# A change to a kernel

A Trainium2 kernel in raw Bass. Each change is traced through the code before it is run; then its result is given, and at the end why.

## The inputs

The reference program's inputs, by name, type and shape:

~~~text
x: float32 [2, 1024, 256]
ctx_1024: float32 [2, 64, 256]
L0_attn_W_in: float32 [256, 64]
L0_attn_b_in: float32 [64]
L0_attn_W_gate: float32 [256, 256]
L0_attn_b_gate: float32 [256]
L0_attn_W_out: float32 [256, 256]
L0_attn_b_out: float32 [256]
L0_attn_A: float32 [64, 64]
L0_attn_Bm: float32 [64, 64]
L0_attn_C: float32 [256, 64]
L0_attn_D: float32 [256, 64]
L0_xattn_Wq: float32 [256, 256]
L0_xattn_bq: float32 [256]
L0_xattn_Wk: float32 [256, 256]
L0_xattn_bk: float32 [256]
L0_xattn_Wv: float32 [256, 256]
L0_xattn_bv: float32 [256]
L0_xattn_Wo: float32 [256, 256]
L0_xattn_bo: float32 [256]
L0_ffn_Wr: float32 [256, 8]
L0_ffn_br: float32 [8]
L0_ffn_W_up: float32 [4, 256, 682]
L0_ffn_b_up: float32 [4, 682]
L0_ffn_W_down: float32 [8, 682, 256]
L0_ffn_b_down: float32 [8, 256]
~~~

## The kernel

This version passes the check below. Parts that the changes do not touch are left out, as marked.

~~~python
from contextlib import ExitStack
import concourse.bass as bass
from concourse import mybir
def decoder_block(
    nc, x, ctx, w_in, b_in, w_gate, b_gate, w_out, b_out, a_mat, b_mat, c_mat, d_mat,
    wq, bq, wk, bk, wv, bv, wo, bo, wr, br, w_up, b_up, w_down, b_down, out,
):
    F32, F32R, BF16 = mybir.dt.float32, mybir.dt.float32r, mybir.dt.bfloat16
    F16 = mybir.dt.float16
    I32, U32 = mybir.dt.int32, mybir.dt.uint32
    ALU, ACT, AX = mybir.AluOpType, mybir.ActivationFunctionType, mybir.AxisListType
    B, T, D = x.shape
    P = 128
    KC = D // P
    TOK = B * T
    L = 8
    CH = T // L
    NT = TOK // P
    NB = 4
    BLK = TOK // NB
    TPB = BLK // P
    NS = w_in.shape[1]
    SE = ctx.shape[1]
    DK = 16
    HD = D // DK
    PR = HD // 2
    E = wr.shape[1]
    TOP = TOK // E
    NG = w_up.shape[0]
# ... lines 30 to 32 left out
    FP = FC * P
    FR = F - (FC - 1) * P
    assert 3 * FR + 2 == P
    RW = D + E
# ... lines 37 to 46 left out
    SOFTMAX_AT = (slice(0, NT - TPB), slice(NT - TPB, NT))
    es = ExitStack()
    with es:
# ... lines 50 to 54 left out
        def place(name, shape, dt, at=None):
# ... lines 56 to 59 left out
            if at is None:
                at = top[0]
# ... lines 62 to 68 left out
        ident = place("ident", [P, P], F32)
# ... lines 70 to 110 left out
        br_all = place("br_all", [P, E], F32)
# ... lines 112 to 120 left out
        lgt = place("lgt", [P, NT, E], F32)
        X = place("X", [P, NT, RW], F32)
# ... lines 123 to 189 left out
        idx = place("idx", [P, NT], I32)
        XG = place("XG", [P, NT, RW], F32)
        FTH = place("FTH", [P, 4, KC, TOP], F32R, offset_of["X"])
        FTL = place("FTL", [P, 4, KC, TOP], F32R, end_of["FTH"])
# ... lines 194 to 200 left out
        WUH = place("WUH", [P, 2, KC, FP], F32R)
        WUL = place("WUL", [P, 2, KC, FP], F32R)
# ... lines 203 to 237 left out
        gt = place("gt", [P, E, NT], BF16)
# ... lines 239 to 251 left out
        bank = [es.enter_context(nc.psum_tensor(f"bank{k}", [P, 512], F32)) for k in range(8)]
# ... lines 253 to 255 left out
        def sem(name):
            return es.enter_context(nc.semaphore(name))
# ... lines 258 to 261 left out
        def batch_of(g, later):
            t = g - LAG["lg"] - later
            return t // TPB if 0 <= t < NT and t % TPB == TPB - 1 else None
# ... lines 265 to 275 left out
        def product(name, k):
            turn_of[name] = (k, uses[k])
            uses[k] += 1
# ... lines 279 to 330 left out
        for g in UNITS:
            n = block_of(g, "x1t")
            if n is not None:
# ... lines 334 to 342 left out
            for half in range(2):
                if live(g, "sc"):
                    t = g - LAG["sc"]
                    product(("sc", t // TPB, 2 * (t % TPB) + half), 4 + half)
# ... lines 347 to 353 stand in the diff
                    product(("nmt", block_of(g, "nmt")), 0)
                if half == 0 and live(g, "pv"):
                    product(("pv", g - LAG["pv"]), 7)
            for c in range(KC):
                if block_of(g - c, "q") is not None:
# ... lines 359 to 372 left out
        product("idx", 7)
        FPAIRS = FC // 2
        expert_steps = [("gt", 0)]
        for e in range(E):
# ... lines 377 to 379 left out
            if 0 < e < E - 1:
                expert_steps.append(("gt", e + 1))
            expert_steps.append(("up", e, 1))
            if e == 0:
                expert_steps.append(("gt", 1))
            expert_steps.append(("up", e, 2))
        expert_steps.append(("dn", E - 1))
        UP_BANKS = (0, 1, 2, 7)
        for step in expert_steps:
            if step[0] == "up":
                product(step, UP_BANKS[(step[1] * FPAIRS + step[2]) % len(UP_BANKS)])
            if step[0] == "gt":
                product(step, 5 + step[1] % 2)
            if step[0] == "dn":
                for h in range(2):
                    product(step + (h,), 3 + h)
        for q in range(NT // 2):
            product(("sum", q), (5, 6, 0, 1, 2, 7)[q % 6])
        def bank_of(name):
            return bank[turn_of[name][0]]
        def wait_filled(eng, name):
            k, u = turn_of[name]
            eng.wait_ge(filled[k], u + 1)
        def wait_moved(eng, name):
            k, u = turn_of[name]
            eng.wait_ge(moved[k], u + 1)
# ... lines 406 to 409 left out
        def phase2_over(eng):
            wait_moved(eng, ("lgt", NB - 1))
        def sem_filled(name):
            return filled[turn_of[name][0]]
        def sem_moved(name):
            return moved[turn_of[name][0]]
# ... lines 416 to 418 left out
        x_in = [sem(f"x_in{n}") for n in range(NB)]
# ... lines 420 to 422 left out
        kv_in, bias1_in, bias2_in = sem("kv_in"), sem("bias1_in"), sem("bias2_in")
# ... lines 424 to 447 left out
        lm_made, ex_made, s2_made, routed_made = [
            sem(n) for n in ("lm_made", "ex_made", "s2_made", "routed_made")]
        routed_out, summed_out = sem("routed_out"), sem("summed_out")
        cand_made, cnt_act, rest_made = sem("cand_made"), sem("cnt_act"), sem("rest_made")
# ... lines 452 to 457 stand in the diff
        wu_hi, wu_lo_pool, wu_lo_dve = sem("wu_hi"), sem("wu_lo_pool"), sem("wu_lo_dve")
        wd_hi, wd_lo, wd_lo_dve = sem("wd_hi"), sem("wd_lo"), sem("wd_lo_dve")
        fth_made = sem("fth_made")
        mid_made, mh_made = sem("mid_made"), sem("mh_made")
# ... lines 462 to 477 left out
        def _(sp):
# ... lines 479 to 487 left out
            with nc.allow_non_contiguous_dma(reason="short bias columns"):
# ... lines 489 to 496 left out
                sp.dma_start(bv_all[:], bv.rearrange("(a n) -> a n", a=1).to_broadcast([P, D])).then_inc(kv_in, 16)
# ... lines 498 to 500 left out
            with nc.allow_non_contiguous_dma(reason="short bias columns"):
                sp.dma_start(bo_all[:], bo.rearrange("(a n) -> a n", a=1).to_broadcast([P, D]))\
                    .then_inc(bias2_in, 16)
                sp.dma_start(br_all[:], br.rearrange("(a n) -> a n", a=1).to_broadcast([P, E]))\
                    .then_inc(bias2_in, 16)
                sp.dma_start(wr_s[:, :, 0:E], wr.rearrange("(c p) n -> p c n", p=P)).then_inc(bias2_in, 16)
                full = (FC - 1) * P
                for g in range(NG):
                    sp.dma_start(b_up_c[:, g, 0:FC - 1], b_up[g, 0:full].rearrange("(c p) -> p c", p=P))\
                        .then_inc(bias2_in, 16)
                for k in range(3):
                    sp.dma_start(b_up_c[FR * k:FR * k + FR, :, FC - 1], b_up[:, full:F].rearrange("g p -> p g"))\
                        .then_inc(bias2_in, 16)
# ... lines 514 to 598 left out
        def _(pool):
# ... lines 600 to 608 left out
            pool.tensor_copy(mx_s[NS:P, NS:P], ident[NS:P, NS:P]).then_inc(mx_made, 1)
# ... lines 610 to 662 left out
            for c in range(KC):
                wait_moved(pool, ("kt", c))
                for b in range(B):
                    pool.tensor_tensor(
                        KM[:, b, c], kt_s[:, c, b * SE:(b + 1) * SE].unsqueeze(1).to_broadcast([P, HD // KC, SE]),
                        mask_hi3[:].unsqueeze(2).to_broadcast([P, HD // KC, SE]), ALU.mult).then_inc(km_made, 1)
# ... lines 669 to 671 left out
            pool.tensor_tensor(kl_s[:], kf_s[:], kh_s[:].bitcast(F32), ALU.subtract).then_inc(kl_made, 1)
            pool.wait_ge(kl_made, 1)
            def scale(k, width=1, shifted=True):
                at = slice(k, k + width)
                pool.wait_ge(ln_var, k + width)
                link(pool.tensor_scalar(var_eps[:, at].unsqueeze(2), mean_var[:, at, 1:2], EPS, None, ALU.add))
                pool.tensor_tensor(rstd[:, at], var_eps[:, at], neg_half[:, 0:width], ALU.pow).then_inc(ln_pool, 1)
# ... lines 679 to 683 left out
            for g in UNITS:
# ... lines 685 to 687 left out
                if n is not None:
                    if n == 0:
                        pool.wait_ge(bias2_in, 16 * (6 + NG))
# ... lines 691 to 694 left out
                if live(g, "z2"):
# ... lines 696 to 698 left out
                    if t < BY_POOL:
                        pool.tensor_scalar(X[:, t, 0:D], X[:, t, 0:D], mean_var[:, k, 0:1], rstd[:, k:k + 1],
                                           ALU.subtract, ALU.mult).then_inc(ln2_out, 1)
# ... lines 702 to 707 left out
            def down_low(e):
# ... lines 709 to 713 left out
                pool.tensor_tensor(WDL[:, e % 3, 0:FC - 1], WDR[:, e % 2, 0:FC - 1],
                                   WDH[:, e % 3, 0:FC - 1].bitcast(F32), ALU.subtract)
                pool.wait_ge(wd_masked, e + 1)
                pool.tensor_tensor(WDL[:, e % 3, FC - 1], last, WDH[:, e % 3, FC - 1].bitcast(F32), ALU.add)\
# ... lines 718 to 721 left out
            down_low(1)
            wait_moved(pool, "idx")
            pool.wait_ge(routed_out, 16 * B)
            pool.wait_ge(summed_out, 16 * B)
# ... lines 726 to 732 stand in the diff
                    pool.wait_ge(scattered[e - 1], 32)
                for h in range(2):
                    wait_moved(pool, ("dn", e, h))
                    pool.indirect_dma_start(
                        summed, bass.IndirectOffsetOnAxis(ap=idx[:, 2 * e + h:2 * e + h + 1].bitcast(U32), axis=0),
                        OUT[:, (2 * e + h) % 4, :], None, compute_op=ALU.add).then_inc(scattered[e], 16)
                if e + 3 < LOW_BY_DVE:
                    down_low(e + 3)
                if e == 2:
                    pool.iota(row_id[:], pattern=[[1, NT], [NT, P]], base=0, channel_multiplier=0).then_inc(rows_ready, 1)
                    pool.tensor_copy(own_row[:], idx[:, NT - 2:NT]).then_inc(rows_ready, 1)
                    pool.tensor_copy(ident_r[:], ident[:]).then_inc(rows_ready, 1)
            def lower_half(q):
                pool.wait_ge(yh_made, q + 1)
                pool.tensor_tensor(YL[:, q], Y[:, 2 * (BY_PE + q):2 * (BY_PE + q) + 2, :].rearrange("p t d -> p (t d)"),
                                   YH[:, q].bitcast(F32), ALU.subtract).then_inc(yl_made, 1)
# ... lines 749 to 755 left out
        def _(act):
# ... lines 757 to 764 left out
            def whole(w, src, arrived):
                act.wait_ge(arrived, 16)
                act.activation(w[0][:], src[:], ACT.Copy).then_inc(w_hi, 1)
            whole(WIN, win_s, win_in)
            def x_high(n):
                for c in range(KC):
                    wait_filled(act, ("xt", n, c))
                    act.activation(XH[:, n, c], bank_of(("xt", n, c))[:], ACT.Copy).then_inc(xh_made, 1)
            x_high(0)
            for n in range(NB):
# ... lines 775 to 779 left out
                act.activation(HU[NS:P, n * BLK:(n + 1) * BLK], bank_of(("u", n))[NS:P, :], ACT.Identity,
                               bias=b_in_c[NS:P, :]).then_inc(sem_moved(("u", n)), 1)
                m = POWERS[n]
                wait_filled(act, ("tw", m))
                act.activation(TW[:, n + 1, :], bank[5][0:NS, 0:NS], ACT.Copy).then_inc(moved[5], 1)
# ... lines 785 to 787 left out
            def gate_out(g):
                n, c = g // 2, g % 2
                wait_filled(act, ("gate", g))
                act.activation(G[:, n, c], bank_of(("gate", g))[:], ACT.Sigmoid,
                               bias=b_gate_c[:, c:c + 1]).then_inc(sem_moved(("gate", g)), 1)
            for i in range(L):
                if POWER_AT.get(i, 256) < 256:
                    m = POWER_AT[i]
                    wait_filled(act, ("tw", m))
                    act.activation(TW[:, 4 + i, :], bank[5][0:NS, 0:NS], ACT.Copy).then_inc(moved[5], 1)
                if i == 0:
                    act.wait_ge(bias1_in, 16 * 3)
                if i == 1:
                    wait_filled(act, "cd")
                    act.activation(cdt_s[:], bank[0][:, 0:D], ACT.Copy).then_inc(moved[0], 1)
                    wait_filled(act, "ctx")
                    for c in range(KC):
                        got = bank[1][:, c * P:(c + 1) * P].rearrange("p (b s) -> p b s", b=B)
                        last = act.activation(ctd_s[:, c], got.unsqueeze(2).to_broadcast([P, B, 2, SE]), ACT.Copy)
                    last.then_inc(moved[1], 1)
                if i == 4:
                    wait_filled(act, "w1")
                    act.activation(W1[:], bank[3][:, 0:D], ACT.Copy).then_inc(moved[3], 1)
# ... lines 811 to 815 left out
            for k in range(len(LEVELS)):
# ... lines 817 to 824 left out
                if k == 2:
                    wait_moved(act, ("kt", 0))
                    wait_moved(act, ("kt", 1))
                    got = kt_s[:].rearrange("p c (b s) -> p c b s", b=B)
# ... lines 829 to 831 left out
                if k == 3:
                    act.wait_ge(kf_made, 2)
                    act.activation(kh_s[:], kf_s[:], ACT.Copy).then_inc(kh_made, 1)
# ... lines 835 to 856 left out
            for g in UNITS:
# ... lines 858 to 869 left out
                for half in range(2):
# ... lines 871 to 873 left out
                    if half == 0 and block_of(g, "nmt") is not None:
# ... lines 875 to 884 left out
                        act.activation(QS[KQ:P, n % 2, 0, :], bank[0][0:32, :], ACT.Copy).then_inc(qm_made, 1)
                        act.activation(NMT[0:32, n % 2, :], bank[0][0:32, :], ACT.Copy).then_inc(moved[0], 1)
# ... lines 887 to 898 left out
                if live(g, "att"):
# ... lines 900 to 903 left out
                    act.activation(ATH[:, t % 2], bank_of(("att", t))[:, 0:D], ACT.Copy).then_inc(ath_made, 1)
                n = batch_of(g, 0)
                if n is not None:
                    wait_filled(act, ("lg", n))
                    if n:
                        wait_filled(act, ("lgt", n - 1))
                    act.activation(LGT[:], bank_of(("lg", n))[:, 0:P], ACT.Copy).then_inc(sem_moved(("lg", n)), 1)
                if live(g, "x2t"):
# ... lines 912 to 915 left out
                    act.activation(X2T[:, t % TPB, :], bank_of(("x2t", t))[:, 0:D], ACT.Copy)\
                        .then_inc(sem_moved(("x2t", t)), 1)
# ... lines 918 to 922 left out
            act.activation(X[:, :, D:RW], S2[:], ACT.Copy).then_inc(routed_made, 1)
# ... lines 924 to 934 left out
            def up_high(g, part=None):
# ... lines 936 to 941 left out
                if part is None:
                    act.activation(WUH[:, g % 2], WUR[:, g % 2], ACT.Copy).then_inc(wu_hi, 1)
# ... lines 944 to 947 left out
            def tokens_spread(part):
                at = slice(part * NT // 2, (part + 1) * NT // 2)
# ... lines 950 to 968 left out
            def middle_high(e, p):
# ... lines 970 to 981 left out
                if p < FPAIRS - 1:
                    act.activation(MH[:, e % 4, 2 * p:2 * p + 2], mid, ACT.Copy).then_inc(mh_made, 1)
                else:
                    act.activation(MH[:, e % 4, FC - 2], mid[:, 0], ACT.Copy)
                    act.activation(MH[:, e % 4, FC - 1], mid[:, 1], ACT.Identity, bias=stack_one[:, 0:1],
                                   scale=stack_sign[:, 0:1]).then_inc(mh_made, 1)
# ... lines 988 to 998 stand in the diff
                        down_high(e + 1)
                    if step[2] == 1 and e % GS == 0 and 2 <= e // GS + 1 < NG:
                        up_high(e // GS + 1)
            for h in range(2):
                wait_filled(act, ("dn", E - 1, h))
                act.activation(OUTH[:, h], bank[3 + h][:, 0:D], ACT.Copy, scale=XG[:, NT - 2 + h, D + E - 1:D + E])\
                    .then_inc(outh_made, 1)
            for q in range(UNITS_BY_PE):
                act.wait_ge(y_in[BY_PE + q], 16)
                act.activation(YH[:, q], Y[:, 2 * (BY_PE + q):2 * (BY_PE + q) + 2, :].rearrange("p t d -> p (t d)"),
                               ACT.Copy).then_inc(yh_made, 1)
# ... lines 1010 to 1012 left out
        def _(pe):
            order = [0] * 8
            def turn(name):
                k, u = turn_of[name]
                assert order[k] == u, name
                order[k] += 1
                if u:
                    pe.wait_ge(moved[k], u)
                return bank[k]
# ... lines 1022 to 1049 left out
            def x_transposed(n):
                pe.wait_ge(x_in[n], 16)
                for c in range(KC):
# ... lines 1053 to 1055 left out
                    last.then_inc(sem_filled(("xt", n, c)), 1)
# ... lines 1057 to 1060 left out
            for n in range(NB):
                if n + 1 < NB:
                    x_transposed(n + 1)
                if n == 0:
                    pe.wait_ge(ab_in, 48)
                    o = turn("ab")
                    pe.transpose(o[0:NS, 0:P], ab_s[:, :], ident[:]).then_inc(filled[3], 1)
# ... lines 1068 to 1074 left out
                ]).then_inc(sem_filled(("u", n)), 1)
# ... lines 1076 to 1096 left out
            def gate_half(g, half):
# ... lines 1098 to 1103 left out
                if half == 1:
                    last.then_inc(sem_filled(("gate", g)), 1)
            for i in range(L):
                o = turn(("step", i))
                if i:
                    wait_moved(pe, ("step", i - 1))
                pe.matmul(o[0:NS, 0:B * CH], ab_s[:], hu4[:, :, i, :], start=True, stop=True)\
                    .then_inc(sem_filled(("step", i)), 1)
# ... lines 1112 to 1161 left out
            def state_output(n):
# ... lines 1163 to 1165 left out
                for c in range(KC):
                    o = turn(("y", n, c))
                    pe.matmul(o[:, :], W1[:, c * P:(c + 1) * P], HU[:, n * BLK:(n + 1) * BLK], start=True, stop=True)\
                        .then_inc(sem_filled(("y", n, c)), 1)
# ... lines 1170 to 1173 left out
            def mixer_out(t):
# ... lines 1175 to 1181 left out
                last.then_inc(sem_filled(("z1", t)), 1)
# ... lines 1183 to 1189 left out
            def queries(n, c):
# ... lines 1191 to 1195 left out
                last.then_inc(sem_filled(("q", n, c)), 1)
            def high_scores(t, c):
# ... lines 1198 to 1203 left out
                pe.matmul(o[:, :], QH[:, n % 2, c, s * P:(s + 1) * P],
                          KM[:, n // 2, c].rearrange("p h k -> p (h k)"), start=True, stop=True)\
                    .then_inc(sem_filled(("mx", t, c)), 1)
# ... lines 1207 to 1213 left out
            def scores(m, j):
# ... lines 1215 to 1224 left out
                pe.matmul(o[:, :], KS[:, j, m // 2, :], QS[:, r, j, :], start=True, stop=True)\
                    .then_inc(sem_filled(("sc", m, j)), 1)
            def weighted(t, half):
# ... lines 1228 to 1237 left out
                if half == 1:
                    last.then_inc(sem_filled(("pv", t)), 1)
            def attention_transposed(t):
# ... lines 1241 to 1244 left out
                last.then_inc(sem_filled(("att", t)), 1)
            def attention_out(t):
# ... lines 1247 to 1250 left out
                ]).then_inc(sem_filled(("z2", t)), 1)
            def x2_transposed(t):
# ... lines 1253 to 1256 left out
                last.then_inc(sem_filled(("x2t", t)), 1)
            def logits(n, parts):
                if n == 0:
                    pe.wait_ge(bias2_in, 16 * (6 + NG))
# ... lines 1261 to 1267 left out
                if TPB - 1 in parts:
                    last.then_inc(sem_filled(("lg", n)), 1)
            def logits_transposed(n):
                o = turn(("lgt", n))
                wait_moved(pe, ("lg", n))
                pe.transpose(o[:, 0:P], LGT[:], ident[:]).then_inc(sem_filled(("lgt", n)), 1)
            for g in UNITS:
                if live(g, "z1"):
                    mixer_out(g - LAG["z1"])
                if block_of(g, "x1t") is not None:
# ... lines 1278 to 1280 left out
                        state_output(n)
                for q in GATE_UNITS.get(g, ()):
                    gate_half(q, 0)
                    gate_half(q, 1)
                for half in range(2):
# ... lines 1286 to 1292 stand in the diff
                    if half == 0 and block_of(g, "nmt") is not None:
                        maxima_transposed(block_of(g, "nmt"))
                    if live(g, "pv"):
                        weighted(g - LAG["pv"], half)
                for c in range(KC):
                    if block_of(g - c, "q") is not None:
                        queries(block_of(g - c, "q"), c)
                if live(g, "att"):
# ... lines 1301 to 1306 stand in the diff
                if n == NB - 1:
                    logits(n, (TPB - 1,))
                if g - LAG["x2t"] == NT - 1:
                    logits(NB - 1, range(TPB - 1))
                if live(g, "x2t"):
                    x2_transposed(g - LAG["x2t"])
            pe.wait_ge(s2_made, 2)
            o = turn("st")
            pe.transpose(o[:, 0:P], S2[:].rearrange("p t e -> p (t e)"), ident[:]).then_inc(filled[0], 1)
            pe.wait_ge(masks_made, 1)
            for r in range(ROUNDS):
                o = turn(("tot", r))
# ... lines 1319 to 1321 left out
                pe.matmul(o[:, 0:3], same_expert[:], cnt[:, r, :], start=False, stop=True)\
                    .then_inc(sem_filled(("tot", r)), 1)
# ... lines 1324 to 1333 left out
            o = turn("pe")
# ... lines 1335 to 1337 left out
            first_rows = cie[:].rearrange("p (e b) j -> p e b j", b=B)[:, :, 0, NT // B - 1:NT // B]
            pe.matmul(second, ones_b[:], first_rows.to_broadcast([P, E, NT // B]), start=False, stop=False)
            pe.matmul(o[:, 0:P], ones_b[:], rows_g, start=False, stop=True).then_inc(filled[5], 1)
            o = turn("ids")
# ... lines 1342 to 1345 left out
                                 OHT[:, t].rearrange("p s e -> p (s e)"), start=(t == 0), stop=(t == NT - 1))
            last.then_inc(filled[6], 1)
            pe.wait_ge(lh_made, 1)
            o = turn("idx")
            pe.matmul(o[:, 0:16], lh[:].rearrange("p a l -> p (a l)"), mask_16[:], start=True, stop=True)\
# ... lines 1351 to 1359 stand in the diff
            def up(e, p):
                g = e // GS
                if p == 0:
# ... lines 1363 to 1373 stand in the diff
                last.then_inc(sem_filled(("up", e, p)), 1)
            def down(e):
                pe.wait_ge(wd_hi, e + 1)
                wait_down_low(pe, e)
                for h, p in ((0, 0), (1, 0), (0, 1), (0, 2), (1, 1), (1, 2)):
                    o = turn(("dn", e, h)) if p == 0 else bank_of(("dn", e, h))
                    if h == 0:
                        wait_moved(pe, ("up", e, p))
                    cols = slice(h * P, (h + 1) * P)
                    for f in range(2 * p, 2 * p + 2):
                        if f < FC - 1:
                            for k, (a, b) in enumerate(((MH, WDH), (MH, WDL), (ML, WDH))):
                                pe.matmul(o[:, 0:D], a[:, e % 4, f, cols], b[:, e % 3, f],
                                          start=(f == 0 and k == 0), stop=False)
                        else:
                            pe.matmul(o[:, 0:D], ML[:, e % 4, f, cols], WDL[:, e % 3, f], start=False, stop=True)\
                                .then_inc(filled[3 + h], 1)
            wait_moved(pe, "st")
            wait_moved(pe, "idx")
# ... lines 1393 to 1400 left out
            for q in range(NT // 2):
# ... lines 1402 to 1405 left out
                for i in range(2):
                    at = slice(i * D, (i + 1) * D)
# ... lines 1408 to 1415 left out
                last.then_inc(sem_filled(("sum", q)), 1)
        @block.vector
        def _(dve):
            link = chain(dve, dve_step)
            def low(w, src, n):
                dve.wait_ge(w_hi, n)
                dve.tensor_tensor(w[1][:], src[:], w[0][:].bitcast(F32), ALU.subtract).then_inc(w_lo, 1)
            low(WIN, win_s, 1)
            def x_low(n):
                for c in range(KC):
                    dve.wait_ge(xh_made, KC * n + c + 1)
                    dve.tensor_tensor(XL[:, n, c], bank_of(("xt", n, c))[:], XH[:, n, c].bitcast(F32), ALU.subtract)\
                        .then_inc(sem_moved(("xt", n, c)), 1)
# ... lines 1429 to 1455 left out
            def masks(part):
# ... lines 1457 to 1473 left out
                if part == 2:
                    link(dve.tensor_copy(step_f[:], tok_i[:]))
                    for b in range(B):
                        at = slice(b * NT // B, (b + 1) * NT // B)
# ... lines 1478 to 1495 left out
            for i in range(L):
                name = ("step", i)
                wait_filled(dve, name)
                got = bank_of(name)[0:NS, 0:B * CH].rearrange("p (b c) -> p b c", b=B)
                dst = hu4[:, :, i + 1, :] if i + 1 < L else HS[:, :, 1:CH + 1]
                dve.tensor_copy(dst, got).then_inc(sem_moved(name), 1)
# ... lines 1502 to 1505 left out
            for k, d in enumerate(LEVELS):
                name = ("carry", k)
                wait_filled(dve, name)
                if k == 0:
                    wait_moved(dve, ("step", L - 1))
                else:
                    wait_moved(dve, ("carry", k - 1))
                dve.tensor_tensor(HS[:, :, 1 + d:CH + 1], HS[:, :, 1 + d:CH + 1],
                                  bank_of(name)[0:NS, 0:B * (CH - d)].rearrange("p (b c) -> p b c", b=B), ALU.add)\
                    .then_inc(sem_moved(name), 1)
                if k in V_AT:
# ... lines 1517 to 1520 left out
                    got, bias = [w.rearrange("p (j h d) -> p j h d", j=PR, h=2) for w in (bank[4 + b][:, 0:D], bv_all[:])]
# ... lines 1522 to 1527 left out
            for q in range(4):
# ... lines 1529 to 1532 left out
                got = bank_of(name)[0:NS, :].rearrange("p (i b c) -> p b i c", i=2, b=B)[:, :, i0:, :]
                dve.tensor_tensor(to, to, got, ALU.add).then_inc(sem_moved(name), 1)
            def gated(n):
                for c in range(KC):
                    wait_filled(dve, ("y", n, c))
                    wait_moved(dve, ("gate", 2 * n + c))
                    dve.tensor_tensor(G[:, n, c], bank_of(("y", n, c))[:], G[:, n, c], ALU.mult)\
                        .then_inc(sem_moved(("y", n, c)), 1)
            gated(0)
            gated(1)
            def add(which, t, name):
# ... lines 1544 to 1547 left out
                dve.tensor_tensor(r, bank_of(name)[:, 0:D], r, ALU.add).then_inc(sem_moved(name), 1)
# ... lines 1549 to 1556 left out
            def maxima(t, c):
                name = ("mx", t, c)
                wait_filled(dve, name)
                half = HD // KC
                dve.tensor_reduce(NMF[:, t % 2, c * half:(c + 1) * half],
                                  bank_of(name)[:].rearrange("p (h k) -> p h k", k=SE), AX.X, ALU.max,
                                  negate=True).then_inc(sem_moved(name), 1)
# ... lines 1564 to 1569 left out
                if n >= 2 and s == 0:
                    wait_filled(dve, ("nmt", n - 2))
                dve.tensor_copy(NMS[:, n % 2, s, :, 0, :], by_pair(t)).then_inc(nm_hi, 1)
            def maxima_low(t):
                dve.wait_ge(nm_hi, t + 1)
# ... lines 1575 to 1580 stand in the diff
                dve.wait_ge(ln_pool, k + 1)
                dve.tensor_scalar(X[:, t, 0:D], X[:, t, 0:D], mean_var[:, k, 0:1], rstd[:, k:k + 1],
                                  ALU.subtract, ALU.mult).then_inc(ln2_out_dve, 1)
            def largest(part):
                at = SOFTMAX_AT[part]
                wait_moved(dve, ("lgt", (NB - 2, NB - 1)[part]))
                link(dve.tensor_reduce(mxl[:, at], lgt[:, at], AX.X, ALU.max))
                dve.tensor_tensor(lm[:, at], lgt[:, at], mxl[:, at].unsqueeze(2).to_broadcast([P, at.stop - at.start, E]),
                                  ALU.subtract).then_inc(lm_made, 1)
            def probabilities(part):
                at = SOFTMAX_AT[part]
                dve.wait_ge(ex_made, part + 1)
                link(dve.tensor_reduce(sm[:, at], ex[:, at], AX.X, ALU.add))
                link(dve.reciprocal(rcp[:, at], sm[:, at]))
                dve.tensor_tensor(S2[:, at], ex[:, at], rcp[:, at].unsqueeze(2).to_broadcast([P, at.stop - at.start, E]),
# ... lines 1596 to 1598 left out
            def inverse_sums(t):
                wait_filled(dve, ("pv", t))
                dve.reciprocal(REC[:, t % 2, :].unsqueeze(2), weighted_sums(t)[:, :, DK:DK + 1]).then_inc(rec_made, 1)
            def attended(t):
# ... lines 1603 to 1605 left out
                dve.tensor_tensor(ATT[:, t % TPB, :].rearrange("p (h d) -> p h d", d=DK), weighted_sums(t)[:, :, 0:DK],
                                  REC[:, t % 2, :].unsqueeze(2).to_broadcast([P, HD, DK]), ALU.mult)\
                    .then_inc(sem_moved(("pv", t)), 1)
            for g in UNITS:
                z1, mx, pv, z2 = [g - LAG[k] for k in ("z1", "mx", "pv", "z2")]
                if live(g, "z1"):
                    add(1, z1, ("z1", z1))
# ... lines 1613 to 1619 left out
                if live(g, "z1"):
                    statistics(1, z1, ("z1", z1))
                if live(g, "mx"):
                    maxima(mx, 1)
# ... lines 1624 to 1637 stand in the diff
                    inverse_sums(pv)
                if live(g, "mx"):
                    maxima_low(mx)
                if live(g, "pv"):
                    attended(pv)
                for c in range(KC):
                    n = block_of(g - c, "q")
                    if n is not None:
                        dve.wait_ge(q_hi, KC * n + c + 1)
                        dve.scalar_tensor_tensor(QL[:, n % 2, c], bank_of(("q", n, c))[:], bq_c[:, c:c + 1],
                                                 QH[:, n % 2, c].bitcast(F32), ALU.add, ALU.subtract)\
                            .then_inc(sem_moved(("q", n, c)), 1)
                if live(g - 1, "z2") and BY_POOL <= z2 - 1 < LATE - 1:
                    second_normalise(z2 - 1)
                if live(g, "att"):
                    t = g - LAG["att"]
                    dve.wait_ge(ath_made, t + 1)
                    dve.tensor_tensor(ATL[:, t % 2].rearrange("p c k -> p (c k)"), bank_of(("att", t))[:, 0:D],
                                      ATH[:, t % 2].rearrange("p c k -> p (c k)").bitcast(F32), ALU.subtract)\
                        .then_inc(sem_moved(("att", t)), 1)
                if live(g, "z2"):
                    add(2, z2, ("z2", z2))
# ... lines 1660 to 1665 stand in the diff
                    masks(part)
                if z2 == NT - 1:
                    largest(0)
                if z2 == NT:
# ... lines 1670 to 1675 left out
            dve.tensor_copy(ident_e, ident[:, 0:E])
# ... lines 1677 to 1682 left out
            for r in range(ROUNDS):
# ... lines 1684 to 1701 left out
                dve.tensor_scalar(junk_n[:], bank_of(name)[:, 0:3], TOP - 0.5, 0.0, ALU.is_ge, ALU.add,
                                  accum_out=over[:, r:r + 1]).then_inc(sem_moved(name), 1)
# ... lines 1704 to 1728 left out
            dve.tensor_tensor(flat(cxe), flat(cie), flat(eq), ALU.subtract).then_inc(prefix_in, 1)
            dve.tensor_scalar(sl[2][:], ge[:], -4096.0, 4096.0, ALU.mult, ALU.add)
            wait_filled(dve, "pg")
            dve.tensor_tensor(flat(sl[0]), bank[4][:, 0:P], flat(gt), ALU.mult).then_inc(moved[4], 1)
# ... lines 1733 to 1742 left out
            def one_hot(out, k, b):
                at = slice(b * h, (b + 1) * h)
# ... lines 1745 to 1756 left out
            dve.tensor_tensor(ym[:], bank[6][:, 0:P].rearrange("p (s e) -> p s e", e=E),
                              mask_own[:].unsqueeze(1).to_broadcast([P, 16, E]), ALU.mult).then_inc(moved[6], 1)
            wait_moved(dve, "ids")
            link(dve.tensor_reduce(lk[:], ym[:], AX.X, ALU.add))
            dve.tensor_tensor(lh[:], lk[:].unsqueeze(1).to_broadcast([P, 8, 16]),
                              mask_lo3[:].unsqueeze(2).to_broadcast([P, 8, 16]), ALU.mult).then_inc(lh_made, 1)
            wait_filled(dve, "idx")
            dve.tensor_copy(idx[:], bank[7][:, 0:16]).then_inc(moved[7], 1)
# ... lines 1765 to 1773 left out
            def middle_low(e, p):
# ... lines 1775 to 1777 left out
                if p < FPAIRS - 1:
                    fs = slice(2 * p, 2 * p + 2)
                    dve.tensor_tensor(ML[:, e % 4, fs], mid, MH[:, e % 4, fs].bitcast(F32), ALU.subtract)\
                        .then_inc(sem_moved(("up", e, p)), 1)
                else:
                    dve.tensor_tensor(ML[:, e % 4, FC - 2], mid[:, 0], MH[:, e % 4, FC - 2].bitcast(F32), ALU.subtract)
                    dve.scalar_tensor_tensor(ML[:, e % 4, FC - 1], mid[:, 1], stack_low[:, 0:1],
                                             MH[:, e % 4, FC - 1].bitcast(F32), ALU.mult, ALU.add)\
                        .then_inc(sem_moved(("up", e, p)), 1)
            def down_low(e):
                dve.wait_ge(wd_hi, e + 1)
                dve.tensor_tensor(WDL[:, e % 3, 0:FC - 1], WDR[:, e % 2, 0:FC - 1],
                                  WDH[:, e % 3, 0:FC - 1].bitcast(F32), ALU.subtract)
                dve.scalar_tensor_tensor(WDL[:, e % 3, FC - 1], WDR[:, e % 2, FC - 1], stack_low[:, 1:2],
                                         WDH[:, e % 3, FC - 1].bitcast(F32), ALU.mult, ALU.add)\
                    .then_inc(wd_lo_dve, 1)
# ... lines 1794 to 1802 stand in the diff
                        down_low(e + 1)
                    if step[2] == 2 and e % GS == 0 and e // GS + 1 < NG:
                        g = e // GS + 1
                        dve.wait_ge(wu_hi, g + 1)
                        dve.tensor_tensor(WUL[:, g % 2], WUR[:, g % 2], WUH[:, g % 2].bitcast(F32),
                                          ALU.subtract).then_inc(wu_lo_dve, 1)
                    if step[2] == 2 and e in (E - 3, E - 2):
                        h = e - (E - 3)
                        dve.wait_ge(rows_ready, 2)
                        wait_up_low(dve, NG - 1)
                        dve.tensor_scalar(ROWS[h][:], row_id[:], own_row[:, h:h + 1], None, ALU.is_equal)\
                            .then_inc(rows_made, 1)
                if step[0] == "dn" and e < E - 1:
                    experts_out(e)
            for h in range(2):
                dve.wait_ge(outh_made, h + 1)
                dve.scalar_tensor_tensor(OUTL[:, h], bank[3 + h][:, 0:D], XG[:, NT - 2 + h, D + E - 1:D + E],
                                         OUTH[:, h].bitcast(F32), ALU.mult, ALU.subtract).then_inc(moved[3 + h], 1)
            def last_sum(q):
                if q < BY_PE:
# ... lines 1823 to 1825 left out
                    dve.tensor_tensor(r, bank_of(("sum", q))[:], r, ALU.add).then_inc(sem_moved(("sum", q)), 1)
# ... lines 1827 to 1840 left out
            def last_shift(group):
                t0, count = LAST_GROUPS[group]
                at = slice(2 * NT + t0, 2 * NT + t0 + count)
                dve.wait_ge(ln_pool, 2 * NT + group + 1)
                dve.scalar_tensor_tensor(shift[:, at].unsqueeze(2), mean_var[:, at, 0:1], -1.0,
                                         rstd[:, at].unsqueeze(2), ALU.mult, ALU.mult).then_inc(ln3_shift, 1)
            def last_normalise(group):
                t0, count = LAST_GROUPS[group]
                dve.wait_ge(ln_pool, 2 * NT + group + 1)
                for t in range(t0, t0 + count):
                    k = 2 * NT + t
                    dve.tensor_scalar(Y[:, t, :], added(t), mean_var[:, k, 0:1], rstd[:, k:k + 1],
                                      ALU.subtract, ALU.mult).then_inc(ln3_out_dve, 1)
# ... lines 1854 to 1881 left out
~~~

## The check

Each version is built for the chip and then run in the instruction-level simulator with its race detector on. The run must end, and the outputs must be finite and agree with the reference within bounds. A version can fail by a data race, a semaphore race, a deadlock, NaN or inf, wrong values, a read of memory that it has not written, or a refusal by the build. The simulator fills memory that was never written with NaN and refuses most reads of bytes that still belong to an earlier tile. The race detector takes semaphore waits and drains, with what follows from them, as order. Queue order serves between TensorE's matmuls and transposes, except in the row-tile case below; on another engine it does not order a compute instruction's write after an earlier compute instruction's read, whatever the distance. It also counts as data races, when nothing orders them, two engines on one PSUM bank and 32-partition quadrant, reads included; two matmuls from different row tiles of one tiling mode into one bank and quadrant; and two Pool instructions in which different Q7 cores both read or both write the same 16 partitions, the cores being counted from each operand's start partition. A wait on an engine's compute instruction covers its earlier compute instructions. Most reads of SBUF or PSUM bytes last written under another tensor's name are refused, padding included.

## Change 1, to the kernel above

~~~diff
--- before.py
+++ after.py
@@ -347,7 +347,7 @@
                 if half == 1 and batch_of(g, 0) is not None:
                     product(("lg", batch_of(g, 0)), 2 if batch_of(g, 0) == NB - 1 else 1)
                 if half == 1 and batch_of(g, 1) is not None:
-                    product(("lgt", batch_of(g, 1)), 1)
+                    product(("lgt", batch_of(g, 1)), 4 if batch_of(g, 1) >= NB - 2 else 1)
                 if live(g, "mx"):
                     product(("mx", g - LAG["mx"], half), 2 + half)
                 if half == 0 and block_of(g, "nmt") is not None:
@@ -452,6 +452,7 @@
         cnt_made, rt_made, prefix_in, slots_made, onehot_made, lh_made = [
             sem(n) for n in ("cnt_made", "rt_made", "prefix_in", "slots_made", "onehot_made", "lh_made")]
         gathered = [sem(f"gathered{e}") for e in range(E)]
+        first_rows_in, first_turned = sem("first_rows_in"), sem("first_turned")
         scattered = [sem(f"scattered{e}") for e in range(E)]
         wu_in, wd_in = [sem("wu_in0"), sem("wu_in1")], [sem("wd_in0"), sem("wd_in1")]
         wd_masked, wu_zero, stack_masks = sem("wd_masked"), sem("wu_zero"), sem("stack_masks")
@@ -726,7 +727,7 @@
             for s in range(NT):
                 pool.indirect_dma_start(
                     XG[:, s, :], None, routed,
-                    bass.IndirectOffsetOnAxis(ap=idx[:, s:s + 1].bitcast(U32), axis=0)).then_inc(gathered[s // 2], 16)
+                    bass.IndirectOffsetOnAxis(ap=idx[:, s:s + 1].bitcast(U32), axis=0)).then_inc(gathered[s // 2] if s else first_rows_in, 16)
             down_low(2)
             for e in range(E - 1):
                 if e:
@@ -988,11 +989,16 @@
             for step in expert_steps:
                 e = step[1]
                 if step[0] == "gt":
+                    if e == 0:
+                        act.wait_ge(first_turned, 1)
+                        act.activation(FTH[:, 0, :, 0:P], bank_of(step)[:, :].rearrange("p (c n) -> p c n", c=KC)[:, :, 0:P],
+                                       ACT.Copy).then_inc(fth_made, 1)
                     wait_filled(act, step)
                     if e >= 4:
                         wait_filled(act, ("up", e - 4, FPAIRS - 1))
-                    act.activation(FTH[:, e % 4], bank_of(step)[:, :].rearrange("p (c n) -> p c n", c=KC), ACT.Copy)\
-                        .then_inc(fth_made, 1)
+                    got = bank_of(step)[:, :].rearrange("p (c n) -> p c n", c=KC)
+                    at = slice(P if e == 0 else 0, TOP)
+                    act.activation(FTH[:, e % 4, :, at], got[:, :, at], ACT.Copy).then_inc(fth_made, 1)
                 if step[0] == "up":
                     middle_high(*step[1:])
                     if step[2] == 0 and 3 <= e + 1 < E:
@@ -1286,7 +1292,7 @@
                     if live(g, "sc"):
                         t = g - LAG["sc"]
                         scores(t // TPB, 2 * (t % TPB) + half)
-                    if half == 1 and batch_of(g, 1) is not None:
+                    if half == 1 and batch_of(g, 1) is not None and batch_of(g, 1) < NB - 2:
                         logits_transposed(batch_of(g, 1))
                     if live(g, "mx"):
                         high_scores(g - LAG["mx"], half)
@@ -1301,6 +1307,8 @@
                     attention_transposed(g - LAG["att"])
                 if live(g, "z2"):
                     attention_out(g - LAG["z2"])
+                if batch_of(g, 1) is not None and batch_of(g, 1) >= NB - 2:
+                    logits_transposed(batch_of(g, 1))
                 n = batch_of(g, 0)
                 if n is not None and n < NB - 1:
                     logits(n, range(TPB))
@@ -1351,9 +1359,15 @@
                 .then_inc(filled[7], 1)
             def tokens(e):
                 o = turn(("gt", e))
-                pe.wait_ge(gathered[e], 32)
-                for c in range(KC):
-                    for h in range(2):
+                if e == 0:
+                    pe.wait_ge(first_rows_in, 16)
+                else:
+                    pe.wait_ge(gathered[e], 32)
+                for h in range(2):
+                    if e == 0 and h == 1:
+                        last.then_inc(first_turned, 1)
+                        pe.wait_ge(gathered[e], 16)
+                    for c in range(KC):
                         last = pe.transpose(o[:, (2 * c + h) * P:(2 * c + h + 1) * P],
                                             XG[:, 2 * e + h, c * P:(c + 1) * P], ident[:])
                 last.then_inc(sem_filled(("gt", e)), 1)
@@ -1363,11 +1377,22 @@
                     if e % GS == 0:
                         pe.wait_ge(wu_hi, g + 1)
                         wait_up_low(pe, g)
-                    wait_moved(pe, ("gt", e))
+                    if e == 0:
+                        pe.wait_ge(fth_made, 2)
+                    else:
+                        wait_moved(pe, ("gt", e))
                 o = turn(("up", e, p))
                 for i in range(2):
                     f = 2 * p + i
                     cols = slice(f * P, (f + 1) * P)
+                    if (e, p, i) == (0, 0, 0):
+                        for n, (w, x) in enumerate(((WUH, FTH), (WUL, FTH), (WUH, FTL))):
+                            if x is FTL:
+                                wait_moved(pe, ("gt", e))
+                            for c in range(KC):
+                                pe.matmul(o[:, 0:TOP], w[:, 0, c, cols], x[:, 0, c], start=(n == 0 and c == 0),
+                                          stop=(n == 2 and c == KC - 1))
+                        continue
                     last = split_matmuls(o[:, i * TOP:(i + 1) * TOP], [
                         ((WUH[:, g % 2, c, cols], WUL[:, g % 2, c, cols]), (FTH[:, e % 4, c], FTL[:, e % 4, c]))
                         for c in range(KC)])
@@ -1575,6 +1600,14 @@
                 ns = NMS[:, t // TPB % 2, t % TPB]
                 dve.tensor_tensor(ns[:, :, 1, :], by_pair(t), ns[:, :, 0, :].bitcast(F32), ALU.subtract)\
                     .then_inc(nm_made, 1)
+            def biased(n):
+                if n == 0:
+                    dve.wait_ge(bias2_in, 16 * (6 + NG))
+                wait_filled(dve, ("lgt", n))
+                got = bank_of(("lgt", n))[:, 0:P].rearrange("p (s e) -> p s e", s=TPB)[:, :, 0:E]
+                dve.tensor_tensor(lgt[:, TPB * n:TPB * n + TPB, :], got,
+                                  br_all[:].unsqueeze(1).to_broadcast([P, TPB, E]), ALU.add)\
+                    .then_inc(sem_moved(("lgt", n)), 1)
             LATE = NT - 3
             def second_normalise(t):
                 k = norm_at[2, t]
@@ -1624,14 +1657,8 @@
                 if live(g, "z1"):
                     mean_variance(1, z1)
                 n = batch_of(g, 1)
-                if n is not None:
-                    if n == 0:
-                        dve.wait_ge(bias2_in, 16 * (6 + NG))
-                    wait_filled(dve, ("lgt", n))
-                    got = bank_of(("lgt", n))[:, 0:P].rearrange("p (s e) -> p s e", s=TPB)[:, :, 0:E]
-                    dve.tensor_tensor(lgt[:, TPB * n:TPB * n + TPB, :], got,
-                                      br_all[:].unsqueeze(1).to_broadcast([P, TPB, E]), ALU.add)\
-                        .then_inc(sem_moved(("lgt", n)), 1)
+                if n is not None and n < NB - 2:
+                    biased(n)
                 if live(g, "mx"):
                     maxima_high(mx)
                 if live(g, "pv"):
@@ -1660,6 +1687,9 @@
                     statistics(2, z2, ("z2", z2))
                     if z2 >= LATE:
                         mean_variance(2, z2)
+                n = batch_of(g, 1)
+                if n is not None and n >= NB - 2:
+                    biased(n)
                 if live(g - 1, "z2") and z2 - 1 >= LATE - 1:
                     second_normalise(z2 - 1)
                 for part in TABLES_AT.get(g, ()):
@@ -1794,9 +1824,14 @@
             for step in expert_steps:
                 e = step[1]
                 if step[0] == "gt":
-                    dve.wait_ge(fth_made, e + 1)
-                    dve.tensor_tensor(FTL[:, e % 4], bank_of(step)[:, :].rearrange("p (c n) -> p c n", c=KC),
-                                      FTH[:, e % 4].bitcast(F32), ALU.subtract).then_inc(sem_moved(step), 1)
+                    got = bank_of(step)[:, :].rearrange("p (c n) -> p c n", c=KC)
+                    if e == 0:
+                        dve.wait_ge(fth_made, 1)
+                        dve.tensor_tensor(FTL[:, 0, :, 0:P], got[:, :, 0:P], FTH[:, 0, :, 0:P].bitcast(F32), ALU.subtract)
+                    dve.wait_ge(fth_made, e + 2)
+                    at = slice(P if e == 0 else 0, TOP)
+                    dve.tensor_tensor(FTL[:, e % 4, :, at], got[:, :, at], FTH[:, e % 4, :, at].bitcast(F32),
+                                      ALU.subtract).then_inc(sem_moved(step), 1)
                 if step[0] == "up":
                     middle_low(*step[1:])
                     if step[2] == 1 and LOW_BY_DVE <= e + 1 < E:
~~~

### Trace

1. The hunks in order.
- 347: `("lgt", n)` for n >= NB - 2 = 2 takes bank 4 instead of bank 1; `turn_of` and `uses` of banks 1 and 4 change.
- 452: new semaphores `first_rows_in`, `first_turned`.
- 726: gather s = 0 into `XG[:, 0, :]` increments `first_rows_in`; `gathered[0]` gets only s = 1.
- 988: ScalarE splits the copy of `("gt", 0)` into `FTH[:, 0, :, 0:P]`, after `first_turned`, and `FTH[:, 0, :, P:TOP]`; `fth_made` gains one increment.
- 1286, 1301: TensorE issues `logits_transposed` for n = 2, 3 after `attention_out`.
- 1351: `tokens` loops h outside c; for e = 0 it waits `first_rows_in`, increments `first_turned`, waits `gathered[0]` at 16.
- 1363: `up(0, 0)` waits `fth_made` 2, runs six matmuls for i = 0, and waits for `moved` of `("gt", 0)` before `FTL`.
- 1575, 1624, 1660: the bias add becomes `biased(n)`, later in the unit for n = 2, 3; it reads the `lgt` bank, writes `lgt`.
- 1794: VectorE splits the `FTL` subtraction for e = 0; waits on `fth_made` become 1 and e + 2.

2. Shapes. `idx` is filled from `bank[7][:, 0:16]`, so NT = 16. Gathers go to `gathered[s // 2]`, one per expert, so E = 8 and TOP = 2048 / 8 = 256. The bank view `p (c n) -> p c n` fills `FTH[:, e % 4]` of shape [P, KC, TOP] from 512 columns, so KC = 2. `product(step, 5 + step[1] % 2)` puts `("gt", 0)` in bank 5. A [P, 512] F32 tensor is 2 KiB a partition, exactly one bank, on all four quadrants.

3. Gather counts. s = 0 brings `first_rows_in` to 16, s = 1 brings `gathered[0]` to 16, s = 2, 3 bring `gathered[1]` to 32, s = 14, 15 bring `gathered[7]` to 32. TensorE waits 16, 16, 32, 32: each wait is the full count of its DMAs. Any other wait on `gathered[0]` at 32 would stand in lines left out; none is printed.

4. `tokens(0)` by hand. The output slice is `(2 * c + h) * P`.
- h = 0: c = 0 writes columns 0:128, c = 1 writes 256:384, both from `XG[:, 0]`.
- `last.then_inc(first_turned, 1)` is attached to the c = 1 transpose, the engine instruction itself.
- `pe.wait_ge(gathered[e], 16)`.
- h = 1: c = 0 writes 128:256, c = 1 writes 384:512, from `XG[:, 1]`; the last increments `filled[5]`.
For e = 1 to 7 the four slices are the same set in a new order, read only after `wait_filled`. The layout is unchanged.

5. ScalarE at `("gt", 0)`. `act.wait_ge(first_turned, 1)`, then the activation reads `[:, :, 0:P]` of the view, columns 0:128 and 256:384 of bank 5. These are the h = 0 outputs, so the read comes after its writers. Is it ordered against the h = 1 transposes, which write the same bank on the same 128 partitions?
- TensorE's only wait between h = 0 and h = 1 is `gathered[0]` at 16. That count comes from a Pool DMA issued after `wait_moved(pool, "idx")`, `routed_out` and `summed_out`; none of these follows ScalarE's read.
- ScalarE's read waits on `first_turned` alone; `wait_filled(act, step)` stands after it.
Neither side waits for the other. The columns are disjoint, but the Trainium skill, page "PSUM — Partial Sum Buffer", states that two engines on one bank and quadrant collide even at different addresses, and the check counts such a pair as a data race. TensorE's writes to 128:256 and 384:512 and ScalarE's read of 0:128 and 256:384 are an unordered pair on bank 5, on every schedule.

6. VectorE at `("gt", 0)`. `dve.wait_ge(fth_made, 1)` orders its first subtraction after ScalarE's first copy, which covers the read of `FTH[:, 0, :, 0:P]`. It also reads `got[:, :, 0:P]` from bank 5. That wait implies only `first_turned`, so the read is unordered with the h = 1 transposes. ScalarE's second copy waits `filled[5]`, not VectorE, so it reads bank 5 unordered with this read as well. Two more conflicts on the same bank, both after the one in step 5.

7. `fth_made` counts. ScalarE: 1 and 2 for e = 0, 3 for e = 1, 9 for e = 7. VectorE waits e + 2: 2, 3, 9. They agree, and all increments come from one engine. The second subtraction for e = 0 increments `moved[5]`; a wait on it covers the first subtraction. `FTH` and `FTL` `[:, 0]` are written in full by the two halves, 0:128 and 128:256. They lie over `X`; the lines that end the use of `X` are partly left out, though `first_turned` follows the gathers, which follow `routed_out`.

8. `up(0, 0)`. `fth_made` at 2 covers both halves of `FTH[:, 0]`. n = 0, 1 read `FTH`; before n = 2 `wait_moved(pe, ("gt", e))` covers `FTL`. Only the first matmul has `start`, on columns 0:256; 256 fp32 fits the bank. After `continue`, i = 1 sets `last` through `split_matmuls` on 256:512, whose body is left out, and its group opens after the first has ended. `sem_filled` rides on that later matmul; matmuls complete in program order by the Trainium skill, page "TensorE: Matmul & The Clock Gate". This place closes.

9. Bank 4 order. In the list's code, a unit's products go in the order `sc` half 0 to bank 4, `sc` half 1 to bank 5, then `lgt` for n >= 2 to bank 4, each where it is live. TensorE's code keeps that order: `scores` for both halves, then `logits_transposed` for n >= 2 later in the same unit's code, each where it is live, before the next unit. `assert order[k] == u` holds for the printed names; other bank 4 names in the loop are left out. Bank 1 loses two turns, and `turn_of` renumbers the rest. `turn` waits `moved[4]` at u before the transpose, and the next user waits for the increment in `biased`.

10. Can the later `biased(n)` deadlock? The transpose needs the move of `sc` half 0 (ScalarE lines left out) and `moved` of `("lg", n)` from the earlier unit. VectorE's `biased(n)` follows `add(2, z2, ...)`, which needs `attention_out`, issued before the transpose. ScalarE's `wait_filled(act, ("lgt", n - 1))` points at an earlier unit. `largest(0)` waits for `("lgt", 2)` and stands after `biased` in the unit, so its own queue has issued the increment if `LAG`, left out, places it there. No cycle appears in the printed lines.

11. Weighing. The bank 4 move shows no fault in what is printed, though it runs earlier and rests partly on unseen lines. The counts on `gathered`, `first_rows_in` and `fth_made` close. Steps 5 and 6 give unordered accesses by two engines to bank 5, certain whatever the timing, since no semaphore links them. The first expected is ScalarE's early copy after `first_turned` against TensorE's h = 1 transposes. The forecast is a data race.

Verdict before the run: it fails with a data race (chance of passing: 4 in 100).

### Result

The version failed with a data race.

~~~text
PsumBankConflict: PSUM bank conflict (core 0): Activation READ(bank5) and the earlier PE WRITE(bank5) both use PSUM bank 5, partitions 0-31, and nothing orders them: the earlier instruction is PE instruction #729 and engine Activation is only synchronized with PE instructions through #727.
Prior Instruction I-2898 :  PE Matmult out=[dt.float32@bank5_set+384:[[512, 128], [1, 128]]] in=[dt.float32@ident_49_set:[[128, 128], [1, 128]], dt.float32@XG_166_set+392:[[4224, 128], [1, 128]]] start_tensor_calc=True stop_tensor_calc=True is_transpose=True tile_size=(128, 128) tile_position=(0, 0)  update:S[filled5]++1
Current Instruction I-1390 : ACT Activation wait:S[first_turned]>=1 out=[dt.float32r@FTH_167_set:[[2048, 128], [256, 2], [1, 128]]] in=[dt.float32@bank5_set:[[512, 128], [256, 2], [1, 128]], 0, 1, 0] func=ActivationFunctionType.Copy  update:S[fth_made]++1
~~~

## Trying a fix

Step 5 found it: ScalarE's I-1390, released by `first_turned`, reads `bank5` unordered with TensorE's I-2898 (#729), whose output starts at column 384. A repair must order both early reads, step 6's VectorE one included, before the h = 1 transposes; one VectorE increment and one TensorE wait do.

~~~diff
--- before.py
+++ after.py
@@ -1368,4 +1368,5 @@
                         last.then_inc(first_turned, 1)
                         pe.wait_ge(gathered[e], 16)
+                        pe.wait_ge(first_turned, 2)
                     for c in range(KC):
                         last = pe.transpose(o[:, (2 * c + h) * P:(2 * c + h + 1) * P],
@@ -1828,5 +1829,6 @@
                     if e == 0:
                         dve.wait_ge(fth_made, 1)
-                        dve.tensor_tensor(FTL[:, 0, :, 0:P], got[:, :, 0:P], FTH[:, 0, :, 0:P].bitcast(F32), ALU.subtract)
+                        dve.tensor_tensor(FTL[:, 0, :, 0:P], got[:, :, 0:P], FTH[:, 0, :, 0:P].bitcast(F32), ALU.subtract)\
+                            .then_inc(first_turned, 1)
                     dve.wait_ge(fth_made, e + 2)
                     at = slice(P if e == 0 else 0, TOP)
~~~

`first_turned` reaches 2 only after VectorE's early read, which follows ScalarE's through `fth_made` 1, so the h = 1 transposes and ScalarE's second copy come after both. The second increment is ordered after ScalarE's wait for 1. The new wait could deadlock only if a left-out line before VectorE's steps needs later TensorE work, which is unlikely. The remaining risk is a fault hidden in the change, such as a left-out wait on `gathered[0]`. Chance of passing: 85 in 100.

The patched version passed the check.

The run confirms that `first_turned` at 2 orders both early reads before the h = 1 transposes, in the simulator only, as the patched version was not run on a chip. The patch cures the fault; it gives up overlap of the second-half transposes with those reads, which a separate bank for the first half would keep. The try's "must" is too strict: a repair can also keep the two halves in different banks. "could deadlock only if a left-out line before VectorE's steps" is too narrow: one before ScalarE's steps could too, and its "unlikely" was a guess.

## Why change 1 failed

The deciding rule, from the check: two engines on one bank and 32-partition quadrant need an order, whatever the columns. The Trainium skill, page "PSUM — Partial Sum Buffer", reports `PSUM_COLLISION` and wrong read data for such pairs, so a run on the chip can go wrong when the two overlap in time (not run). Before the change `wait_filled(act, step)` preceded ScalarE's only read, and VectorE's followed through `fth_made`.

The trace in hindsight. Step 5 decided it, and its pair is the one reported. The message also bears out the slices of step 4 (offset 384, stride 256) and, from step 2, KC = 2 and TOP = 256 (`XG` row 4224 = 16 × 264). The two further conflicts of step 6 were not reached; the patched version orders VectorE's early read before the h = 1 transposes, and so before ScalarE's second copy. Step 7 is wrong in one detail: `first_turned` follows only the gather of s = 0, not all the gathers. That one gather follows `routed_out`, so the order that the step draws from it still holds. Steps 3, 7, 8, 9 and 10 rested partly on left-out lines. The patch leaves the `lgt` move to bank 4, the `fth_made` counts and `gathered[0]` at 16 in place, so the pass settles those doubts, for the simulator only.

To carry over. When a change lets ScalarE or VectorE start reading part of a PSUM product early, list every access by another engine to that bank and quadrant, the TensorE writes still to come and the other engine's reads alike, and look for waits that order it against the early read. Disjoint columns give no protection; a separate bank or quadrant, or a wait for the early reads, does.
